# A change to a kernel

A Trainium2 kernel in raw Bass. Each change is traced through the code before it is run; then its result is given, and at the end why.

## The inputs

From the reference program:

~~~python
kernel_name = 'mk_adaln_d1_jaxref_r8_2db6c0'
_drawn_inputs = setup_inputs
def setup_inputs(seed: int=0):
    np.random.seed(seed)
    _w = jnp.asarray
    def _L0_attn_setup():
        import jax, jax.numpy as jnp
        import numpy as np
        BH = 32
        BW = 32
        key = jax.random.key(seed)
        k1, k2, k3, k4 = jax.random.split(key, 4)
        B, S, K, N = (2, 256, 512, 512)
        data = jax.random.normal(k1, (B, S, K), dtype=jnp.float32)
        weight = jax.random.normal(k2, (N, K), dtype=jnp.float32) * 0.02
        bias = jax.random.normal(k3, (N,), dtype=jnp.float32) * 0.02
        Nb, Kb = (N // BH, K // BW)
        block_on = jax.random.uniform(k4, (Nb, Kb)) < 0.3
        mask = jnp.repeat(jnp.repeat(block_on, BH, axis=0), BW, axis=1).astype(jnp.int32)
        return {'data': data, 'mask': mask, 'weight': weight, 'bias': bias}
    _L0_attn_in = _L0_attn_setup()
    def _L0_ffn_setup():
        import jax, jax.numpy as jnp
        import numpy as np
        DIM = 512
        HID = 1376
        R = 16
        SCALING = 32.0 / 16.0
        def _lora_linear(x, w, a, b):
            base = jnp.einsum('bsd,od->bso', x, w)
            low = jnp.einsum('bsr,or->bso', jnp.einsum('bsd,rd->bsr', x, a), b)
            return base + low * SCALING
        key = jax.random.key(seed)
        ks = jax.random.split(key, 10)
        s_in = 1.0 / np.sqrt(DIM)
        s_hid = 1.0 / np.sqrt(HID)
        return {'x': jax.random.normal(ks[0], (4, 256, DIM), jnp.float32), 'w1': jax.random.normal(ks[1], (HID, DIM), jnp.float32) * s_in, 'w3': jax.random.normal(ks[2], (HID, DIM), jnp.float32) * s_in, 'w2': jax.random.normal(ks[3], (DIM, HID), jnp.float32) * s_hid, 'lora_A1': jax.random.normal(ks[4], (R, DIM), jnp.float32) * s_in, 'lora_B1': jax.random.normal(ks[5], (HID, R), jnp.float32) * 0.02, 'lora_A3': jax.random.normal(ks[6], (R, DIM), jnp.float32) * s_in, 'lora_B3': jax.random.normal(ks[7], (HID, R), jnp.float32) * 0.02, 'lora_A2': jax.random.normal(ks[8], (R, HID), jnp.float32) * s_hid, 'lora_B2': jax.random.normal(ks[9], (DIM, R), jnp.float32) * 0.02}
    _L0_ffn_in = _L0_ffn_setup()
    _L0_c = _w((lambda *s: np.random.randn(*s).astype(np.float32) * 0.05)(2, 512))
    _L0_wmod = _w((lambda *s: np.random.randn(*s).astype(np.float32) * 0.05)(512, 6 * 512) * 512 ** (-0.5))
    _d = {'L0_attn_data': _L0_attn_in['data'], 'L0_attn_mask': _L0_attn_in['mask'], 'L0_attn_weight': _L0_attn_in['weight'], 'L0_attn_bias': _L0_attn_in['bias'], 'L0_ffn_w1': _L0_ffn_in['w1'], 'L0_ffn_w3': _L0_ffn_in['w3'], 'L0_ffn_w2': _L0_ffn_in['w2'], 'L0_ffn_lora_A1': _L0_ffn_in['lora_A1'], 'L0_ffn_lora_B1': _L0_ffn_in['lora_B1'], 'L0_ffn_lora_A3': _L0_ffn_in['lora_A3'], 'L0_ffn_lora_B3': _L0_ffn_in['lora_B3'], 'L0_ffn_lora_A2': _L0_ffn_in['lora_A2'], 'L0_ffn_lora_B2': _L0_ffn_in['lora_B2'], 'L0_c': _L0_c, 'L0_wmod': _L0_wmod}
    _x0 = _d['L0_attn_data']
    _d['L0_attn_data'] = jax.random.normal(jax.random.fold_in(jax.random.key(seed), 1), (2, 512, 512), dtype=_x0.dtype)
    del _x0
    return _d
def setup_inputs(seed=0):
    import zlib
    import numpy as np
    out = dict(_drawn_inputs(seed))
    spreads = {}
    factors = {'L0_attn_bias': 8.0}
    for name, (base, spread) in spreads.items():
        noise = np.random.default_rng([zlib.crc32(name.encode()), seed]).standard_normal(out[name].shape)
        drawn = base * np.exp(spread * noise) if base else spread * noise
        out[name] = jnp.asarray(drawn.astype(out[name].dtype))
    for name, factor in factors.items():
        out[name] = (out[name] * factor).astype(out[name].dtype)
    return out
~~~

## The kernel

This version passes the check below. Parts that the changes do not touch are left out, as marked.

~~~python
from contextlib import ExitStack
import numpy as np
import concourse.bass as bass
from concourse import mybir
P = 128
ALU = mybir.AluOpType
ACT = mybir.ActivationFunctionType
AX = mybir.AxisListType
F32 = mybir.dt.float32
F32R = mybir.dt.float32r
I32 = mybir.dt.int32
B, S, D, HID, R = 2, 512, 512, 1376, 16
BLOCK = 32
SCALING = 32.0 / 16.0
EPS = 1e-05
GATE_MIN = 0.25
KT = D // P
T = S // P
TILES = B * T
NORMS = 2 * TILES
HT = -(-HID // P)
WIDTH = [min(P, HID - j * P) for j in range(HT)]
NB = D // BLOCK
HALF = D // 2
SLOTS = 4
EARLY_TILES = 2
WARM_MATMULS = 10
RANKS = 4 * R
QUAD = 32
SHIFT_A, SCALE_A, GATE_A, SHIFT_F, SCALE_F, GATE_F = range(6)
A2_COLS = -(-HT // 2) * P
LORA_B2, LORA_B13 = 0, 2 * D
# ... lines 33 to 54 stand in the diff
            jobs.append(("turn", STEP_TURN[s]))
# ... lines 56 to 62 stand in the diff
    with ExitStack() as ctx:
        def sb(name, shape, dt=F32, at=ctx):
            return at.enter_context(nc.sbuf_tensor(name, shape, dt))
        def sem(name):
            return ctx.enter_context(nc.semaphore(name))
        xt = sb("xt", [P, B, T, D])
        ht_hi = [sb(f"ht_hi{b}", [P, KT, S], F32R) for b in range(B)]
        ht_lo = [sb(f"ht_lo{b}", [P, KT, S], F32R) for b in range(B)]
        work = sb("work", [P, T, D])
# ... lines 72 to 75 left out
        gate_row = sb("gate_row", [P, D])
        gates_f = sb("gates_f", [P, HALF])
        parts = sb("parts", [P, LORA_COLS], F32R)
        b13 = sb("b13", [P, 2, P], F32R)
        shift = sb("shift", [P, 2, KT, B])
# ... lines 81 to 89 stand in the diff
                up_lo.append(sb(f"w13_lo{j}", [P, KT, 2, WIDTH[j]], F32R, at))
                down_hi.append(sb(f"w2_hi{j}", [P, D], F32R, at))
                down_lo.append(sb(f"w2_lo{j}", [P, D], F32R, at))
        up_hi, up_lo, down_hi, down_lo = [], [], [], []
        weight_tiles(range(EARLY_TILES), ctx)
        with ExitStack() as early:
            mask_sb = sb("mask_sb", [P, KT, D], I32, at=early)
            wa = sb("wa", [P, KT, D], at=early)
            mask_part = sb("mask_part", [P, KT * NB], at=early)
            block_on = sb("block_on", [P, KT * NB], at=early)
            ct = sb("ct", [P, KT, B], at=early)
            silu_c = sb("silu_c", [P, KT, 2, QUAD], at=early)
# ... lines 102 to 108 stand in the diff
            ones = sb("ones", [P, P], F32R, at=early)
            mid = sb("mid", [P, 2, D], at=early)
            hbuf = sb("hbuf", [P, 2, S], at=early)
            const = sb("const", [P, CONST_COLS], at=early)
# ... lines 113 to 118 stand in the diff
        side = [ctx.enter_context(nc.psum_tensor(f"side{n}", [P, 512], F32)) for n in range(2)]
        c_loaded = sem("c_loaded")
        const_loaded = sem("const_loaded")
# ... lines 122 to 126 left out
        wmod_a_loaded = [sem(f"wmod_a_loaded{k}") for k in range(KT)]
        wmod_ga_loaded = sem("wmod_ga_loaded")
        wmod_f_loaded = sem("wmod_f_loaded")
# ... lines 130 to 134 left out
        silu_c_ready = sem("silu_c_ready")
        bias_cleared = sem("bias_cleared")
# ... lines 137 to 143 stand in the diff
        mask_summed = sem("mask_summed")
        mask_out = sem("mask_out")
        block_on_ready = sem("block_on_ready")
# ... lines 147 to 152 stand in the diff
        cols_ready = sem("cols_ready")
        gate_out = sem("gate_out")
# ... lines 155 to 166 stand in the diff
        low_by_pool = sem("low_by_pool")
        low_by_dve = sem("low_by_dve")
        attn_out = sem("attn_out")
        attn_gated = sem("attn_gated")
        x1_by_pool = sem("x1_by_pool")
        x1_by_dve = sem("x1_by_dve")
        b13_ready = sem("b13_ready")
        merge_out = sem("merge_out")
        merged = sem("merged")
# ... lines 176 to 184 left out
        down_gated = sem("down_gated")
        x2_by_pool = sem("x2_by_pool")
# ... lines 187 to 190 left out
        def weight_parts(r):
            j, n = divmod(r, 3)
            if n < 2:
                half = slice(n * KT // 2, (n + 1) * KT // 2)
                src = raw[:, r % SLOTS, 0:KT * WIDTH[j]].rearrange("p (k m n) -> p k m n", k=KT // 2, m=2)
                return src, up_hi[j][:, half], up_lo[j][:, half]
            return raw[0:WIDTH[j], r % SLOTS], down_hi[j][0:WIDTH[j]], down_lo[j][0:WIDTH[j]]
        def lora_place(n):
# ... lines 199 to 205 stand in the diff
        def x1_done(n):
            by_pool = sum(m in X1_POOL for m in range(n + 1))
            return (x1_by_pool, by_pool) if n in X1_POOL else (x1_by_dve, n + 1 - by_pool)
        def x2_done(n):
            by_pool = sum(m in X2_POOL for m in range(n + 1))
# ... lines 211 to 218 stand in the diff
            def load_x(b):
                for t in range(T):
                    sp.dma_start(xt[:, b, t], x_rows[b, :, t]).then_inc(x_loaded[b][t], 16)
            def load_attention(k):
                sp.dma_start(mask_sb[:, k], mask[:, k]).then_inc(mask_loaded[k], 16)
                sp.dma_start(wa[:, k], weight[:, k]).then_inc(wa_loaded[k], 16)
            def load_lora(n):
                lo, hi = LORA_CUTS[n]
                if n == LORA_EARLY:
# ... lines 228 to 254 stand in the diff
            sp.wait_ge(stored, 16 * TILES)
# ... lines 256 to 272 stand in the diff
                pool.wait_ge(high_ready, q + 1)
                if q < CHUNKS:
                    pool.wait_ge(h_ready, q + 1)
                    src, tile = hbuf[:, q % 2], (slice(None), k)
                else:
                    src = work[:, k].rearrange("p (k s) -> p k s", k=KT)
                    tile = (slice(None), slice(None), slice(k * P, (k + 1) * P))
                nc.gpsimd.tensor_tensor(ht_lo[b][tile], src, f32(ht_hi[b][tile]), ALU.subtract
# ... lines 281 to 304 stand in the diff
                nc.gpsimd.tensor_tensor(xt[:, b, t], mid[:, n % 2], xt[:, b, t], ALU.add).then_inc(x1_by_pool, 1)
            def add_x2(n):
# ... lines 307 to 350 stand in the diff
            low(13)
            spread(6)
            low(14)
            spread(7)
            low(15)
# ... lines 356 to 366 stand in the diff
            act.dma_start(ct[:], c).then_inc(c_loaded, 16)
            act.dma_start(const[:], consts).then_inc(const_loaded, 16)
            for row in range(2):
                act.dma_start(bias_raw[row * QUAD:row * QUAD + 1], bias[row:row + 1]).then_inc(bias_loaded, 16)
# ... lines 371 to 373 left out
            nc.scalar.activation(silu_c[:, :, 1, 0:1], ct[:, :, 1:2], ACT.Silu).then_inc(silu_c_ready, 1)
            act.wait_ge(bias_loaded, 32)
            act.wait_ge(bias_cleared, 1)
# ... lines 377 to 406 stand in the diff
                        work[:, t, k * P:(k + 1) * P], src[:, k * P:(k + 1) * P], ACT.Identity,
                        bias=shift[:, second, k, b:b + 1], scale=one_plus[:, second, k, b:b + 1])
                last.then_inc(h_ready, 1)
# ... lines 410 to 413 left out
            def weight_high(r):
                act.wait_ge(merged, r + 1)
                src, dst, _ = weight_parts(r)
                nc.scalar.activation(dst, src, ACT.Copy).then_inc(w_high_ready, 1)
            def gate_abs(n):
                act.wait_ge(gate_out, n + 1)
                if n:
                    act.wait_ge(gates_ready, 1)
                nc.scalar.activation(g[:, 0:HALF], gate_bank(n)[:, 0:HALF], ACT.Abs, scale=2.0
                                     ).then_inc(gate_abs_ready, 1)
            def lora_high(n):
                lo, hi = LORA_CUTS[n]
                act.wait_ge(lora_loaded[n], 16)
                nc.scalar.activation(parts[:, lo:hi], lora_place(n), ACT.Copy).then_inc(parts_high_ready, 1)
# ... lines 428 to 453 stand in the diff
                more = s + 1 < HT
# ... lines 455 to 473 left out
        def _(dve):
            nc.vector.memset(f32(ht_lo[1][:, 0]), 1.0).then_inc(warm_ready, 1)
            def moment(n):
                i, t = divmod(n, T)
                b, second = PASSES[i]
                if second:
                    dve.wait_ge(*x1_done(T * b + t))
                else:
                    dve.wait_ge(x_loaded[b][t], 16)
                if n >= 2:
                    dve.wait_ge(moments_ready, n - 1)
                nc.vector.bn_stats(stats[:, n % 2], xt[:, b, t]).then_inc(stats_ready, 1)
                dve.wait_ge(stats_ready, n + 1)
                nc.vector.bn_aggr(moments[:, n], stats[:, n % 2]).then_inc(moments_ready, 1)
            def norm(n):
                i, t = divmod(n, T)
                b, _ = PASSES[i]
                dve.wait_ge(rstd_ready, n + 1)
                if i:
# ... lines 493 to 498 stand in the diff
                dve.wait_ge(high_ready, q + 1)
# ... lines 500 to 510 stand in the diff
                nc.vector.tensor_reduce(mask_part[:, k * NB:(k + 1) * NB],
                                        mask_sb[:, k].rearrange("p (n c) -> p n c", c=BLOCK),
                                        AX.X, ALU.add).then_inc(mask_summed, 1)
# ... lines 514 to 520 stand in the diff
                tile = wa[:, k].rearrange("p (n c) -> p n c", c=BLOCK)
                nc.vector.tensor_tensor(tile, tile, block_on[:, blocks].unsqueeze(2).broadcast_to([P, NB, BLOCK]),
                                        ALU.mult).then_inc(wa_masked, 1)
# ... lines 524 to 526 left out
            def gates_of(n):
                dst = (gates_a, gates_f)[n]
                dve.wait_ge(gate_abs_ready, n + 1)
                nc.vector.tensor_scalar(dst[:], gate_bank(n)[:, 0:HALF], 0.0, -0.5, ALU.is_ge, ALU.add
                                        ).then_inc(gate_sign_ready, 1)
                dve.wait_ge(gate_sign_ready, n + 1)
                nc.vector.scalar_tensor_tensor(dst[:], g[:, 0:HALF], 2 * GATE_MIN, dst[:], ALU.max, ALU.mult
# ... lines 534 to 550 stand in the diff
                nc.vector.tensor_tensor(xt[:, b, t], mid[:, n % 2], xt[:, b, t], ALU.add).then_inc(x1_by_dve, 1)
            def merge(r):
                src, _, _ = weight_parts(r)
                rows = WIDTH[r // 3] if r % 3 == 2 else P
                cols = D if r % 3 == 2 else KT * WIDTH[r // 3]
# ... lines 556 to 562 stand in the diff
                dve.wait_ge(w_high_ready, r + 1)
                nc.vector.tensor_tensor(low_part, src, f32(high), ALU.subtract).then_inc(w_ready, 1)
# ... lines 565 to 571 stand in the diff
                if n in X2_POOL:
                    return
                dve.wait_ge(down_gated, n + 1)
# ... lines 575 to 636 stand in the diff
            for s in range(B * HT):
# ... lines 638 to 652 left out
                if more:
                    merge(3 * (s + 1) + 2)
                dve.wait_ge(g_high_ready, s + 1)
# ... lines 656 to 670 stand in the diff
            for n in range(T, TILES):
                down_end(n)
        @block.tensor
        def _(pe):
            def free_side(job):
# ... lines 676 to 678 left out
                else:
# ... lines 680 to 682 left out
                    elif kind == "turn":
                        pe.wait_ge(h_ready, CHUNKS + index + 1)
                    else:
                        pe.wait_ge(merged, index + 1)
# ... lines 687 to 701 stand in the diff
                    last = nc.tensor.transpose(dst[:, t * P:(t + 1) * P], work[:, t, k * P:(k + 1) * P], ident[:])
# ... lines 703 to 722 stand in the diff
            def gate_rows(n, dst):
# ... lines 724 to 741 stand in the diff
                    for t in range(T):
                        if b:
                            pe.wait_ge(attn_gated, t + 1)
# ... lines 745 to 766 left out
                for t in range(T):
                    nc.tensor.matmul(acc[t][:], ht_lo[b][:, k, t * P:(t + 1) * P], wa_hi[k][:], start=False, stop=False)
# ... lines 769 to 775 stand in the diff
                        at = LORA_A13 + (n * KT // 2 + k) * P
                        last = nc.tensor.matmul(dst[:, k * 2 * w:(k + 1) * 2 * w], parts[:, at:at + P],
# ... lines 778 to 797 left out
            def down(s, t):
# ... lines 799 to 807 left out
                last = nc.tensor.matmul(acc[t][:], lo, down_hi[j][0:w], start=False, stop=(j == HT - 1))
                if j == HT - 1:
                    last.then_inc(down_out, 1)
# ... lines 811 to 865 stand in the diff
                if s == HT:
                    pe.wait_ge(high_ready, CHUNKS + T)
                    pe.wait_ge(low_by_pool, CHUNKS + T - len(LOW_DVE))
# ... lines 869 to 888 left out
def launch_inputs(x, mask, weight, bias, w1, w3, w2, a1, b1, a3, b3, a2, b2, c, wmod):
    def by_feature(m):
        return m.reshape(KT, P, -1).transpose(1, 0, 2)
    ffn = np.zeros((3 * HT, P, D), np.float32)
# ... lines 893 to 898 left out
    lora = np.zeros((P, LORA_COLS), np.float32)
    for n, (a, b) in enumerate(((a1, b1), (a3, b3))):
        rows = slice(n * RANKS, (n + 1) * RANKS)
# ... lines 902 to 905 left out
        at = LORA_A2 + (j // 2) * P
        lora[(j % 2) * RANKS:(j % 2 + 1) * RANKS, at:at + w] = stack(a2[:, j * P:j * P + w])
    p = np.arange(P)
    consts = np.zeros((P, CONST_COLS), np.float32)
# ... lines 910 to 914 left out
    return {
        "x": x.reshape(B * S, D),
        "mask": by_feature(mask.T),
        "weight": by_feature(weight.T),
        "bias": np.tile(bias, (2, 1)),
# ... lines 920 to 925 stand in the diff
    }
# ... lines 927 to 941 left out
    build(nc, out=out, **args)
    return run_bass_kernel_spmd(nc, [arrays], core_ids=[0]).results[0]["out"]
~~~

## The check

Each version is built for the chip and then run in the instruction-level simulator with its race detector on. The run must end, and the outputs must be finite and agree with the reference within bounds. A version can fail by a data race, a semaphore race, a deadlock, NaN or inf, wrong values, a read of memory that it has not written, or a refusal by the build. The simulator fills memory that was never written with NaN and refuses most reads of bytes that still belong to an earlier tile. The race detector takes semaphore waits and drains, with what follows from them, as order. Queue order serves between TensorE's matmuls and transposes, except in the row-tile case below; on another engine it does not order a compute instruction's write after an earlier compute instruction's read, whatever the distance. It also counts as data races, when nothing orders them, two engines on one PSUM bank and 32-partition quadrant, reads included; two matmuls from different row tiles of one tiling mode into one bank and quadrant; and two Pool instructions in which different Q7 cores both read or both write the same 16 partitions, the cores being counted from each operand's start partition. A wait on an engine's compute instruction covers its earlier compute instructions. Most reads of SBUF or PSUM bytes last written under another tensor's name are refused, padding included.

## Change 1, to the kernel above

~~~diff
--- before.py
+++ after.py
@@ -33,22 +33,24 @@
 LORA_A13 = LORA_B13 + HID
 LORA_A2 = LORA_A13 + D
 LORA_COLS = LORA_A2 + A2_COLS
-LORA_EARLY = 2
-LORA_CUTS = [(LORA_B2, LORA_B13 + 2 * P), (LORA_A13, LORA_A2 + P),
+LORA_EARLY = 3
+LORA_CUTS = [(LORA_B13, LORA_B13 + 2 * P), (LORA_A13, LORA_A2 + P), (LORA_B2, LORA_B13),
              (LORA_B13 + 2 * P, LORA_A13), (LORA_A2 + P, LORA_COLS)]
+LORA_A = (1, 4)
 LORA_RAW = sum(hi - lo for lo, hi in LORA_CUTS[0:LORA_EARLY])
 BLOCK_ONES, KEEP_B, KEEP_A = 0, P, P + 1
 HALF_ON = P + 2
 CONST_COLS = P + 4
 PASSES = [(0, 0), (1, 0), (0, 1), (1, 1)]
 CHUNKS = 12
-LOW_DVE = (5, 7, 9, 11)
-X1_POOL = (0, 2, 4, 5, 6, 7)
+LOW_DVE = (0, 8, 9, 10, 11)
+X1_POOL = (1, 3, 4, 5, 6, 7)
 X2_POOL = (0, 1, 2, T, T + 2)
 STEP_TURN = {3: 0, 4: 1, 5: 2, 6: 3}
 MERGES = [("merge", r) for r in range(3 * HT)]
+FIRST_MERGES = 2
 def side_jobs():
-    jobs = [("gate", 1), *MERGES[0:3]]
+    jobs = [("gate", 1), MERGES[2]]
     for s in range(HT):
         jobs += MERGES[3 * (s + 1):3 * (s + 2)]
         if s in STEP_TURN:
@@ -56,7 +58,7 @@
     return jobs
 SIDE_JOBS = side_jobs()
 SIDE = {job: n for n, job in enumerate(SIDE_JOBS)}
-def build(nc, x, mask, weight, bias, ffn, lora, c, wmod, identity, consts, out):
+def build(nc, x, mask, weight, bias, ffn, lora, c, wmod_a, wmod, identity, consts, out):
     x_rows = x.rearrange("(b p t) d -> b p t d", b=B, p=P)
     out_rows = out.rearrange("b (p t) d -> b p t d", p=P)
     wmod_rows = wmod.rearrange("(k p) n -> p k n", p=P)
@@ -81,9 +83,10 @@
         one_plus = sb("one_plus", [P, 2, KT, B])
         stats = sb("stats", [P, 2, 6])
         moments = sb("moments", [P, NORMS, 2])
-        var_eps = sb("var_eps", [P, NORMS])
         rstd = sb("rstd", [P, NORMS])
-        factors = sb("factors", [P, 3])
+        exponent = sb("exponent", [P, T])
+        centre = sb("centre", [P, T])
+        half_on = sb("half_on", [P, 2])
         def weight_tiles(js, at):
             for j in js:
                 up_hi.append(sb(f"w13_hi{j}", [P, KT, 2, WIDTH[j]], F32R, at))
@@ -102,7 +105,8 @@
             bias_raw = sb("bias_raw", [QUAD + 1, D], at=early)
             mod_rows = sb("mod_rows", [P, HALF], at=early)
             gates_a = sb("gates_a", [P, HALF], at=early)
-            wmod_sb = sb("wmod_sb", [P, KT, 6 * D], at=early)
+            wmod_a_sb = sb("wmod_a_sb", [P, KT, KT, 2, P], at=early)
+            wmod_sb = sb("wmod_sb", [P, KT, 4 * D], at=early)
             wa_hi = [sb(f"wa_hi{k}", [P, D], F32R, at=early) for k in range(KT)]
             wa_lo = [sb(f"wa_lo{k}", [P, D], F32R, at=early) for k in range(KT)]
             bias_parts = sb("bias_parts", [P, D], F32R, at=early)
@@ -113,6 +117,7 @@
             lora_raw = sb("lora_raw", [P, LORA_RAW], at=early)
             ident = sb("ident", [P, P], at=early)
         weight_tiles(range(EARLY_TILES, HT), ctx)
+        gate_row_a = [mask_sb[:, b].bitcast(F32) for b in range(B)]
         acc = [ctx.enter_context(nc.psum_tensor(f"acc{t}", [P, D], F32)) for t in range(T)]
         up_a = ctx.enter_context(nc.psum_tensor("up_a", [P, S], F32))
         up_b = ctx.enter_context(nc.psum_tensor("up_b", [P, S], F32))
@@ -137,7 +142,6 @@
         bias_high_ready = sem("bias_high_ready")
         bias_ready = sem("bias_ready")
         ones_ready = sem("ones_ready")
-        exponent_ready = sem("exponent_ready")
         half_on_ready = sem("half_on_ready")
         parts_high_ready = sem("parts_high_ready")
         parts_ready = sem("parts_ready")
@@ -147,6 +151,8 @@
         wa_masked = sem("wa_masked")
         wa_high_ready = sem("wa_high_ready")
         wa_ready = sem("wa_ready")
+        col_a_out = sem("col_a_out")
+        col_a_ready = sem("col_a_ready")
         mod_out = sem("mod_out")
         mod_rows_ready = sem("mod_rows_ready")
         cols_out = sem("cols_out")
@@ -155,12 +161,15 @@
         gate_abs_ready = sem("gate_abs_ready")
         gate_sign_ready = sem("gate_sign_ready")
         gates_ready = sem("gates_ready")
-        gate_row_ready = sem("gate_row_ready")
+        gate_row_loaded = [[sem(f"gate_row_loaded{n}_{b}") for b in range(B)] for n in range(2)]
         stats_ready = sem("stats_ready")
         moments_ready = sem("moments_ready")
+        exponent_ready = sem("exponent_ready")
         variance_ready = sem("variance_ready")
         rstd_ready = sem("rstd_ready")
+        centre_ready = sem("centre_ready")
         normed = sem("normed")
+        normed_by_act = sem("normed_by_act")
         turned = sem("turned")
         h_ready = sem("h_ready")
         high_ready = sem("high_ready")
@@ -199,7 +208,11 @@
             start = sum(hi - lo for lo, hi in LORA_CUTS[n // LORA_EARLY * LORA_EARLY:n])
             return lora_raw[:, start:start + LORA_CUTS[n][1] - LORA_CUTS[n][0]]
         def turn_bank(q):
-            return (side[0], side[1], up_a)[q % 3] if q < 2 * KT else (up_a, up_b)[q % 2]
+            return side[q % 2] if q < 2 * KT else (up_a, up_b)[q % 2]
+        def merge_bank(r):
+            return (up_a, up_b)[r] if r < FIRST_MERGES else side[SIDE[("merge", r)] % 2]
+        def norm_done(i, t):
+            return (normed_by_act, t + 1) if i == 1 else (normed, T * (i - (i > 1)) + t + 1)
         def low_done(q):
             by_dve = sum(n in LOW_DVE for n in range(q + 1))
             return (low_by_dve, by_dve) if q in LOW_DVE else (low_by_pool, q + 1 - by_dve)
@@ -211,8 +224,13 @@
             return (x2_by_pool, by_pool) if n in X2_POOL else (x2_by_dve, n + 1 - by_pool)
         def gate_bank(n):
             return side[SIDE[("gate", 1)] % 2] if n else up_b
-        def mask_bank(k):
-            return up_b if k else acc[1]
+        def load_gates(queue, n, b):
+            dst = gate_row if n else gate_row_a[b]
+            for half in range(2):
+                row = (2 * b + half) * QUAD
+                queue.dma_start(dst[:, half * HALF:(half + 1) * HALF],
+                                (gates_a, gates_f)[n][row:row + 1].unsqueeze(1).broadcast_to([1, P, HALF])
+                                ).then_inc(gate_row_loaded[n][b], 16)
         block = ctx.enter_context(nc.Block())
         @block.sync
         def _(sp):
@@ -228,27 +246,30 @@
                     sp.wait_ge(parts_ready, LORA_EARLY)
                 sp.dma_start(lora_place(n), lora[:, lo:hi]).then_inc(lora_loaded[n], 16)
             def load_mod(lo, hi, loaded):
-                sp.dma_start(wmod_sb[:, :, lo * D:hi * D], wmod_rows[:, :, lo * D:hi * D]).then_inc(loaded, 16)
+                sp.dma_start(wmod_sb[:, :, (lo - GATE_A) * D:(hi - GATE_A) * D], wmod_rows[:, :, lo * D:hi * D]
+                             ).then_inc(loaded, 16)
             load_x(0)
-            load_attention(0)
             for k in range(KT):
-                sp.dma_start(wmod_sb[:, k, 0:GATE_A * D], wmod_rows[:, k, 0:GATE_A * D]).then_inc(wmod_a_loaded[k], 16)
-            for k in range(1, KT):
+                sp.dma_start(wmod_a_sb[:, k], wmod_a[k]).then_inc(wmod_a_loaded[k], 16)
                 load_attention(k)
+            load_mod(GATE_A, SHIFT_F, wmod_ga_loaded)
             load_x(1)
-            load_mod(GATE_A, SHIFT_F, wmod_ga_loaded)
-            for n in range(LORA_EARLY):
-                load_lora(n)
             load_mod(SHIFT_F, GATE_F, wmod_f_loaded)
+            load_lora(0)
+            load_lora(1)
             for r in range(3 * HT):
-                if r == 3:
+                if r == 2:
                     load_mod(GATE_F, GATE_F + 1, wmod_gf_loaded)
+                    load_lora(2)
                 elif r == 4:
                     for n in range(LORA_EARLY, len(LORA_CUTS)):
                         load_lora(n)
                 if r >= SLOTS:
                     sp.wait_ge(w_ready, r - SLOTS + 1)
                 sp.dma_start(raw[:, r % SLOTS], ffn[r]).then_inc(raw_loaded[r % SLOTS], 16)
+            for b in range(B):
+                sp.wait_ge(*((down_gated, T) if b else (gates_ready, 2)))
+                load_gates(sp, 1, b)
             for n in range(TILES):
                 sp.wait_ge(*x2_done(n))
                 sp.dma_start(out_rows[n // T, :, n % T], xt[:, n // T, n % T]).then_inc(stored, 16)
@@ -256,17 +277,17 @@
         @block.gpsimd
         def _(pool):
             nc.gpsimd.memset(silu_c[:], 0.0).then_inc(silu_c_cleared, 1)
-            nc.gpsimd.memset(factors[:, 0:1], -0.5).then_inc(exponent_ready, 1)
+            nc.gpsimd.memset(exponent[:], -0.5).then_inc(exponent_ready, 1)
             nc.gpsimd.memset(f32(bias_parts[:]), 0.0).then_inc(bias_cleared, 1)
             nc.gpsimd.memset(f32(ones[:]), 1.0).then_inc(ones_ready, 1)
-            pool.wait_ge(exponent_ready, 1)
-            def root(i):
-                pool.wait_ge(moments_ready, i + 1)
-                nc.gpsimd.tensor_scalar(var_eps[:, i:i + 1], moments[:, i, 1:2], EPS, None,
-                                        ALU.add).then_inc(variance_ready, 1)
-                pool.wait_ge(variance_ready, i + 1)
-                nc.gpsimd.tensor_tensor(rstd[:, i:i + 1], var_eps[:, i:i + 1], factors[:, 0:1],
-                                        ALU.pow).then_inc(rstd_ready, 1)
+            def root(n, count):
+                pool.wait_ge(moments_ready, n + count)
+                at = slice(n, n + count)
+                nc.gpsimd.tensor_scalar(rstd[:, at], moments[:, at, 1], EPS, None, ALU.add
+                                        ).then_inc(variance_ready, count)
+                pool.wait_ge(variance_ready, n + count)
+                nc.gpsimd.tensor_tensor(rstd[:, at], rstd[:, at], exponent[:, 0:count], ALU.pow
+                                        ).then_inc(rstd_ready, count)
             def low(q):
                 i, k = divmod(q, KT)
                 b, _ = PASSES[i]
@@ -281,24 +302,14 @@
                                         ).then_inc(low_by_pool, 1)
             def spread(j):
                 w = WIDTH[j]
-                pool.wait_ge(parts_ready, LORA_EARLY if j < 2 else len(LORA_CUTS))
+                pool.wait_ge(parts_ready, 1 if j < 2 else len(LORA_CUTS))
                 pool.wait_ge(half_on_ready, 1)
                 if j:
                     pool.wait_ge(merge_out, 3 * (j - 1) + 2)
                 for n in range(2):
                     nc.gpsimd.tensor_scalar(b13[:, n, 0:w],
                                             f32(parts[:, LORA_B13 + j * P:LORA_B13 + j * P + w]),
-                                            factors[:, 1 + n:2 + n], None, ALU.mult).then_inc(b13_ready, 1)
-            def spread_gates(n, b, ended):
-                pool.wait_ge(*ended)
-                pool.wait_ge(gates_ready, n + 1)
-                if b or n:
-                    pool.wait_ge(*((down_gated, T) if n and b else (attn_gated, T * (B * n + b))))
-                for half in range(2):
-                    row = (2 * b + half) * QUAD
-                    nc.gpsimd.partition_broadcast(gate_row[:, half * HALF:(half + 1) * HALF],
-                                                  (gates_a, gates_f)[n][row:row + 1]).then_inc(gate_row_ready, 1)
-                    pool.wait_ge(gate_row_ready, 2 * (B * n + b) + half + 1)
+                                            half_on[:, n:n + 1], None, ALU.mult).then_inc(b13_ready, 1)
             def add_x1(n):
                 b, t = divmod(n, T)
                 pool.wait_ge(attn_gated, n + 1)
@@ -307,44 +318,35 @@
                 b, t = divmod(n, T)
                 pool.wait_ge(down_gated, n + 1)
                 nc.gpsimd.tensor_tensor(xt[:, b, t], work[:, t], xt[:, b, t], ALU.add).then_inc(x2_by_pool, 1)
-            for i in range(T):
-                root(i)
+            pool.wait_ge(ones_ready, 1)
+            pool.wait_ge(exponent_ready, 1)
+            root(0, 2)
+            root(2, 2)
             pool.wait_ge(rstd_ready, T)
             pool.wait_ge(bias_high_ready, 2)
             nc.gpsimd.tensor_tensor(bias_parts[QUAD:QUAD + 1], bias_raw[QUAD:QUAD + 1],
                                     f32(bias_parts[QUAD:QUAD + 1]), ALU.subtract).then_inc(bias_ready, 1)
             pool.wait_ge(bias_ready, 1)
-            low(0)
-            low(1)
-            low(2)
-            root(4)
-            root(5)
-            low(3)
-            root(6)
-            root(7)
-            spread_gates(0, 0, (rstd_ready, 2 * T))
-            low(4)
-            add_x1(0)
-            add_x1(2)
-            low(6)
-            root(8)
-            root(9)
-            root(10)
-            root(11)
+            for q in range(1, KT):
+                low(q)
+            root(T, T)
+            low(KT)
+            add_x1(1)
+            low(KT + 1)
+            add_x1(3)
             spread(0)
-            spread_gates(0, 1, (b13_ready, 2))
-            low(8)
+            root(2 * T, 2)
+            root(2 * T + 2, 2)
+            low(KT + 2)
+            low(KT + 3)
+            for n in range(T, TILES):
+                if n in X1_POOL:
+                    add_x1(n)
             spread(1)
-            low(10)
-            for n in range(T, 2 * T):
-                add_x1(n)
-            spread_gates(1, 0, (x1_by_pool, len(X1_POOL)))
             spread(2)
-            root(12)
-            root(13)
+            root(3 * T, 2)
+            root(3 * T + 2, 2)
             spread(3)
-            root(14)
-            root(15)
             spread(4)
             low(12)
             spread(5)
@@ -356,11 +358,9 @@
             spread(8)
             spread(9)
             spread(10)
-            for n in (0, 1, 2):
-                add_x2(n)
-            spread_gates(1, 1, (x2_by_pool, 3))
-            for n in (T, T + 2):
-                add_x2(n)
+            for n in range(TILES):
+                if n in X2_POOL:
+                    add_x2(n)
         @block.scalar
         def _(act):
             act.dma_start(ident[:], identity).then_inc(ident_loaded, 16)
@@ -377,30 +377,41 @@
             for row in range(2):
                 at = slice(row * QUAD, row * QUAD + 1)
                 nc.scalar.activation(bias_parts[at], bias_raw[at], ACT.Copy).then_inc(bias_high_ready, 1)
-            def mod_evacuate(n):
-                act.wait_ge(mod_out, n + 1)
-                if n:
-                    act.wait_ge(cols_out, n)
+            def mod_evacuate():
+                act.wait_ge(mod_out, 1)
                 nc.scalar.activation(mod_rows[:], up_b[:, 0:HALF], ACT.Copy).then_inc(mod_rows_ready, 1)
-            def modulate(q):
+            def norm(t):
+                act.wait_ge(centre_ready, 1)
+                act.wait_ge(turned, KT)
+                nc.scalar.activation(work[:, t], xt[:, 1, t], ACT.Identity, bias=centre[:, t:t + 1],
+                                     scale=rstd[:, T + t:T + t + 1]).then_inc(normed_by_act, 1)
+            def columns_of(q):
+                i, k = divmod(q, KT)
+                b, second = PASSES[i]
+                return shift[:, second, k, b:b + 1], one_plus[:, second, k, b:b + 1]
+            def high(q):
                 i, k = divmod(q, KT)
                 b, second = PASSES[i]
                 act.wait_ge(turned, q + 1)
-                act.wait_ge(cols_ready, second + 1)
                 if second:
+                    act.wait_ge(cols_ready, 1)
                     act.wait_ge(attn_out, T * (b + 1))
-                src = turn_bank(q)
-                scale, bias_col = one_plus[:, second, k, b:b + 1], shift[:, second, k, b:b + 1]
-                nc.scalar.activation(ht_hi[b][:, k], src[:], ACT.Identity, bias=bias_col, scale=scale
+                else:
+                    act.wait_ge(col_a_ready, k + 1)
+                bias_col, scale = columns_of(q)
+                nc.scalar.activation(ht_hi[b][:, k], turn_bank(q)[:], ACT.Identity, bias=bias_col, scale=scale
                                      ).then_inc(high_ready, 1)
+            def whole(q):
+                act.wait_ge(high_ready, q + 1)
                 if q >= 2:
                     act.wait_ge(*low_done(q - 2))
-                nc.scalar.activation(hbuf[:, q % 2], src[:], ACT.Identity, bias=bias_col, scale=scale
+                bias_col, scale = columns_of(q)
+                nc.scalar.activation(hbuf[:, q % 2], turn_bank(q)[:], ACT.Identity, bias=bias_col, scale=scale
                                      ).then_inc(h_ready, 1)
             def modulate_tile(t):
                 b, second = PASSES[3]
                 act.wait_ge(turned, CHUNKS + t + 1)
-                act.wait_ge(cols_ready, 2)
+                act.wait_ge(cols_ready, 1)
                 src = side[SIDE[("turn", t)] % 2]
                 for k in range(KT):
                     last = nc.scalar.activation(
@@ -428,26 +439,40 @@
             def masked_weight_high(k):
                 act.wait_ge(wa_masked, k + 1)
                 nc.scalar.activation(wa_hi[k][:], wa[:, k], ACT.Copy).then_inc(wa_high_ready, 1)
+            high(0)
             masked_weight_high(0)
-            mod_evacuate(0)
-            modulate(0)
-            modulate(1)
+            whole(0)
             masked_weight_high(1)
-            modulate(2)
+            high(1)
+            whole(1)
             masked_weight_high(2)
-            modulate(3)
+            high(2)
+            whole(2)
+            gate_abs(0)
             masked_weight_high(3)
-            lora_high(0)
-            lora_high(1)
-            gate_abs(0)
+            high(3)
+            whole(3)
+            for b in range(B):
+                act.wait_ge(gates_ready, 1)
+                load_gates(act, 0, b)
+            for t in range(T):
+                norm(t)
             for q in range(KT, 2 * KT):
-                modulate(q)
-            mod_evacuate(1)
+                high(q)
+                whole(q)
+                if q == KT:
+                    lora_high(0)
+                    lora_high(1)
+                elif q == KT + 1:
+                    mod_evacuate()
+                elif q == KT + 2:
+                    weight_high(0)
+                    weight_high(1)
             gate_abs(1)
-            weight_high(0)
-            weight_high(1)
+            lora_high(2)
             for q in range(2 * KT, 3 * KT):
-                modulate(q)
+                high(q)
+                whole(q)
             weight_high(2)
             for s in range(B * HT):
                 w = WIDTH[s % HT]
@@ -493,6 +518,10 @@
                     dve.wait_ge(turned, KT * i)
                 nc.vector.tensor_scalar(work[:, t], xt[:, b, t], moments[:, n, 0:1], rstd[:, n:n + 1],
                                         ALU.subtract, ALU.mult).then_inc(normed, 1)
+            def centres():
+                dve.wait_ge(rstd_ready, 2 * T)
+                nc.vector.scalar_tensor_tensor(centre[:], moments[:, T:2 * T, 0], -1.0, rstd[:, T:2 * T],
+                                               ALU.mult, ALU.mult).then_inc(centre_ready, 1)
             def low(q):
                 i, k = divmod(q, KT)
                 b, _ = PASSES[i]
@@ -500,11 +529,17 @@
                 dve.wait_ge(h_ready, q + 1)
                 nc.vector.tensor_tensor(ht_lo[b][:, k], hbuf[:, q % 2], f32(ht_hi[b][:, k]), ALU.subtract
                                         ).then_inc(low_by_dve, 1)
-            def columns(n):
-                dve.wait_ge(cols_out, n + 1)
+            def columns_a(k):
+                dve.wait_ge(col_a_out, k + 1)
+                at = k * 2 * B
+                nc.vector.tensor_copy(shift[:, 0, k], up_b[:, at:at + B])
+                nc.vector.tensor_scalar(one_plus[:, 0, k], up_b[:, at + B:at + 2 * B], 1.0, None, ALU.add
+                                        ).then_inc(col_a_ready, 1)
+            def columns_f():
+                dve.wait_ge(cols_out, 1)
                 src = up_b[:, 0:HALF].rearrange("p (c v h b) -> p v h c b", c=2, v=2, h=2)
-                nc.vector.tensor_copy(shift[:, n].rearrange("p (h c) b -> p h c b", h=2), src[:, 0, :, :, 0:B])
-                nc.vector.tensor_scalar(one_plus[:, n].rearrange("p (h c) b -> p h c b", h=2), src[:, 1, :, :, 0:B],
+                nc.vector.tensor_copy(shift[:, 1].rearrange("p (h c) b -> p h c b", h=2), src[:, 0, :, :, 0:B])
+                nc.vector.tensor_scalar(one_plus[:, 1].rearrange("p (h c) b -> p h c b", h=2), src[:, 1, :, :, 0:B],
                                         1.0, None, ALU.add).then_inc(cols_ready, 1)
             def mask_sum(k):
                 dve.wait_ge(mask_loaded[k], 16)
@@ -514,7 +549,7 @@
             def mask_weight(k):
                 blocks = slice(k * NB, (k + 1) * NB)
                 dve.wait_ge(mask_out, k + 1)
-                nc.vector.tensor_scalar(block_on[:, blocks], mask_bank(k)[:, blocks], 0.0, None, ALU.is_gt
+                nc.vector.tensor_scalar(block_on[:, blocks], up_a[:, blocks], 0.0, None, ALU.is_gt
                                         ).then_inc(block_on_ready, 1)
                 dve.wait_ge(block_on_ready, k + 1)
                 dve.wait_ge(wa_loaded[k], 16)
@@ -534,17 +569,17 @@
                                                ).then_inc(gates_ready, 1)
             def lora_part(n):
                 lo, hi = LORA_CUTS[n]
-                keep = KEEP_A if n % 2 else KEEP_B
+                keep = KEEP_A if n in LORA_A else KEEP_B
                 dve.wait_ge(parts_high_ready, n + 1)
                 nc.vector.scalar_tensor_tensor(parts[:, lo:hi], f32(parts[:, lo:hi]), const[:, keep:keep + 1],
                                                lora_place(n), ALU.mult, ALU.add).then_inc(parts_ready, 1)
             def attn_gate(n):
                 b, t = divmod(n, T)
                 dve.wait_ge(attn_out, n + 1)
-                dve.wait_ge(gate_row_ready, 2 * (b + 1))
+                dve.wait_ge(gate_row_loaded[0][b], 32)
                 if n >= 2:
                     dve.wait_ge(*x1_done(n - 2))
-                nc.vector.tensor_tensor(mid[:, n % 2], acc[t][:], gate_row[:], ALU.mult).then_inc(attn_gated, 1)
+                nc.vector.tensor_tensor(mid[:, n % 2], acc[t][:], gate_row_a[b], ALU.mult).then_inc(attn_gated, 1)
             def add_x1(n):
                 b, t = divmod(n, T)
                 dve.wait_ge(attn_gated, n + 1)
@@ -556,7 +591,7 @@
                 dve.wait_ge(raw_loaded[r % SLOTS], 16 * (r // SLOTS + 1))
                 dve.wait_ge(merge_out, r + 1)
                 w = raw[0:rows, r % SLOTS, 0:cols]
-                nc.vector.scalar_tensor_tensor(w, side[SIDE[("merge", r)] % 2][0:rows, 0:cols], SCALING, w,
+                nc.vector.scalar_tensor_tensor(w, merge_bank(r)[0:rows, 0:cols], SCALING, w,
                                                ALU.mult, ALU.add).then_inc(merged, 1)
             def weight_low(r):
                 src, high, low_part = weight_parts(r)
@@ -565,7 +600,7 @@
             def down_end(n):
                 b, t = divmod(n, T)
                 dve.wait_ge(down_out, n + 1)
-                dve.wait_ge(gate_row_ready, 2 * (B + b + 1))
+                dve.wait_ge(gate_row_loaded[1][b], 32)
                 if b:
                     dve.wait_ge(*x2_done(n - T))
                 nc.vector.tensor_tensor(work[:, t], acc[t][:], gate_row[:], ALU.mult).then_inc(down_gated, 1)
@@ -575,62 +610,54 @@
                 nc.vector.tensor_tensor(xt[:, b, t], work[:, t], xt[:, b, t], ALU.add).then_inc(x2_by_dve, 1)
             moment(0)
             moment(1)
+            moment(2)
             norm(0)
-            moment(2)
             norm(1)
             moment(3)
+            mask_sum(0)
             norm(2)
-            mask_sum(0)
             norm(3)
+            columns_a(0)
             mask_weight(0)
-            dve.wait_ge(const_loaded, 16)
-            nc.vector.tensor_copy(factors[:, 1:3], const[:, HALF_ON:HALF_ON + 2]).then_inc(half_on_ready, 1)
+            mask_sum(1)
             masked_weight_low(0)
-            columns(0)
-            mask_sum(1)
+            columns_a(1)
             mask_weight(1)
+            low(0)
             mask_sum(2)
             masked_weight_low(1)
+            columns_a(2)
             mask_weight(2)
             mask_sum(3)
             masked_weight_low(2)
+            columns_a(3)
             mask_weight(3)
+            gates_of(0)
             masked_weight_low(3)
-            moment(4)
-            moment(5)
-            norm(4)
-            moment(6)
-            norm(5)
-            moment(7)
-            norm(6)
-            norm(7)
+            for n in range(T, 2 * T):
+                moment(n)
+            dve.wait_ge(const_loaded, 16)
+            nc.vector.tensor_copy(half_on[:], const[:, HALF_ON:HALF_ON + 2]).then_inc(half_on_ready, 1)
+            centres()
+            for n in range(T):
+                attn_gate(n)
+                if n not in X1_POOL:
+                    add_x1(n)
             lora_part(0)
-            gates_of(0)
             lora_part(1)
-            low(5)
-            attn_gate(0)
-            attn_gate(1)
-            add_x1(1)
-            attn_gate(2)
-            attn_gate(3)
-            add_x1(3)
-            moment(8)
-            moment(9)
-            norm(8)
-            moment(10)
-            norm(9)
-            moment(11)
-            low(7)
-            norm(10)
-            norm(11)
-            columns(1)
-            gates_of(1)
+            for n in range(2 * T, 3 * T):
+                moment(n)
+            for n in range(2 * T, 3 * T):
+                norm(n)
+            columns_f()
             merge(0)
             merge(1)
             weight_low(0)
             weight_low(1)
-            low(9)
-            low(11)
+            gates_of(1)
+            for q in range(2 * KT, 3 * KT):
+                low(q)
+            lora_part(2)
             merge(2)
             for n in range(T, 2 * T):
                 attn_gate(n)
@@ -656,15 +683,12 @@
                 nc.vector.tensor_tensor(g_lo[s % 2][0:w], g[0:w], f32(g_hi[s % 2][0:w]),
                                         ALU.subtract).then_inc(g_low_ready, 1)
                 if s == 1:
-                    moment(12)
-                    moment(13)
-                    norm(12)
-                    moment(14)
-                    norm(13)
-                elif s == 2:
-                    moment(15)
-                    norm(14)
-                    norm(15)
+                    for n in range(3 * T, 4 * T):
+                        moment(n)
+                if s in (1, 2):
+                    n = 3 * T + 2 * (s - 1)
+                    norm(n)
+                    norm(n + 1)
                 if s == HT:
                     for n in range(T):
                         down_end(n)
@@ -687,15 +711,12 @@
                 return side[n % 2]
             def turn(q):
                 i, k = divmod(q, KT)
-                pe.wait_ge(normed, T * (i + 1))
-                if i < 2:
-                    if q >= 3:
-                        pe.wait_ge(h_ready, q - 2)
-                elif q == 2 * KT:
-                    pe.wait_ge(h_ready, 2 * KT - 2)
+                pe.wait_ge(*norm_done(i, T - 1))
+                if q == 2 * KT:
+                    pe.wait_ge(merged, 1)
                 elif q == 2 * KT + 1:
-                    pe.wait_ge(cols_ready, 2)
-                else:
+                    pe.wait_ge(merged, FIRST_MERGES)
+                elif q >= 2:
                     pe.wait_ge(h_ready, q - 1)
                 dst = turn_bank(q)
                 for t in range(T):
@@ -703,20 +724,30 @@
                 last.then_inc(turned, 1)
             def turn_tile(t):
                 dst = free_side(("turn", t))
-                pe.wait_ge(normed, 3 * T + t + 1)
+                pe.wait_ge(*norm_done(3, t))
                 for k in range(KT):
                     last = nc.tensor.transpose(dst[:, k * P:(k + 1) * P], work[:, t, k * P:(k + 1) * P], ident[:])
                 last.then_inc(turned, 1)
-            def mod_chunk(n, k):
-                vectors = (SHIFT_F, SCALE_F) if n else (SHIFT_A, SCALE_A)
-                for q in range(4):
-                    at = vectors[q // 2] * D + q % 2 * HALF
-                    last = nc.tensor.matmul(up_b[q * QUAD:(q + 1) * QUAD, 0:HALF], silu_c[:, k, 0],
-                                            wmod_sb[:, k, at:at + HALF], start=(k == 0), stop=(k == KT - 1))
-                if k == KT - 1:
-                    last.then_inc(mod_out, 1)
-            def columns(n):
-                pe.wait_ge(mod_rows_ready, n + 1)
+            def mod_column(k):
+                pe.wait_ge(wmod_a_loaded[k], 16)
+                if k:
+                    pe.wait_ge(col_a_ready, k)
+                for v in range(2):
+                    at = (2 * k + v) * B
+                    for i in range(KT):
+                        last = nc.tensor.matmul(up_b[:, at:at + B], wmod_a_sb[:, k, i, v], silu_c[:, i, 0, 0:B],
+                                                start=(i == 0), stop=(i == KT - 1))
+                last.then_inc(col_a_out, 1)
+            def mod_rows_f():
+                pe.wait_ge(wmod_f_loaded, 16)
+                for k in range(KT):
+                    for q in range(4):
+                        at = ((SHIFT_F, SCALE_F)[q // 2] - GATE_A) * D + q % 2 * HALF
+                        last = nc.tensor.matmul(up_b[q * QUAD:(q + 1) * QUAD, 0:HALF], silu_c[:, k, 0],
+                                                wmod_sb[:, k, at:at + HALF], start=(k == 0), stop=(k == KT - 1))
+                last.then_inc(mod_out, 1)
+            def columns_f():
+                pe.wait_ge(mod_rows_ready, 1)
                 for c in range(2):
                     last = nc.tensor.transpose(up_b[:, c * P:(c + 1) * P], mod_rows[:, c * P:(c + 1) * P], ident[:])
                 last.then_inc(cols_out, 1)
@@ -724,18 +755,16 @@
                 vector = GATE_F if n else GATE_A
                 for k in range(KT):
                     for q in range(4):
-                        at = vector * D + q % 2 * HALF
+                        at = (vector - GATE_A) * D + q % 2 * HALF
                         last = nc.tensor.matmul(dst[q * QUAD:(q + 1) * QUAD, 0:HALF], silu_c[:, k, q // 2],
                                                 wmod_sb[:, k, at:at + HALF], start=(k == 0), stop=(k == KT - 1))
                 last.then_inc(gate_out, 1)
             def mask_blocks(k):
                 blocks = slice(k * NB, (k + 1) * NB)
                 pe.wait_ge(mask_summed, k + 1)
-                if k == 1:
-                    pe.wait_ge(cols_ready, 1)
-                elif k:
+                if k:
                     pe.wait_ge(block_on_ready, k)
-                nc.tensor.matmul(mask_bank(k)[:, blocks], const[:, BLOCK_ONES:BLOCK_ONES + P], mask_part[:, blocks],
+                nc.tensor.matmul(up_a[:, blocks], const[:, BLOCK_ONES:BLOCK_ONES + P], mask_part[:, blocks],
                                  start=True, stop=True).then_inc(mask_out, 1)
             def attention(b, k):
                 if k == 0:
@@ -769,7 +798,13 @@
             def merge(r):
                 j, n = divmod(r, 3)
                 w = WIDTH[j]
-                dst = free_side(("merge", r))
+                if r == 0:
+                    pe.wait_ge(block_on_ready, KT)
+                elif r == 1:
+                    pe.wait_ge(cols_ready, 1)
+                else:
+                    free_side(("merge", r))
+                dst = merge_bank(r)
                 if n < 2:
                     pe.wait_ge(b13_ready, 2 * (j + 1))
                     for k in range(KT // 2):
@@ -811,55 +846,51 @@
             pe.wait_ge(warm_ready, 1)
             for _ in range(WARM_MATMULS):
                 nc.tensor.matmul(acc[0][:], ht_lo[1][:, 0, 0:P], ht_lo[1][:, 0], start=True, stop=True)
+            pe.wait_ge(silu_c_ready, 2)
+            mod_column(0)
             pe.wait_ge(const_loaded, 16)
             mask_blocks(0)
-            pe.wait_ge(silu_c_ready, 2)
-            for k in range(KT - 1):
-                pe.wait_ge(wmod_a_loaded[k], 16)
-                mod_chunk(0, k)
             pe.wait_ge(ident_loaded, 16)
             turn(0)
             turn(1)
-            turn(2)
-            pe.wait_ge(wmod_a_loaded[KT - 1], 16)
-            mod_chunk(0, KT - 1)
-            columns(0)
+            mod_column(1)
             mask_blocks(1)
             pe.wait_ge(ones_ready, 1)
             pe.wait_ge(bias_ready, 1)
-            pe.wait_ge(block_on_ready, 1)
             attention(0, 0)
+            turn(2)
+            mod_column(2)
             mask_blocks(2)
+            attention(0, 1)
             turn(3)
-            attention(0, 1)
+            mod_column(3)
             mask_blocks(3)
-            attention(0, 2)
-            pe.wait_ge(block_on_ready, KT)
+            pe.wait_ge(col_a_ready, KT)
             pe.wait_ge(wmod_ga_loaded, 16)
             gate_rows(0, up_b)
+            attention(0, 2)
+            attention(0, 3)
             turn(4)
             turn(5)
+            pe.wait_ge(gates_ready, 1)
+            mod_rows_f()
+            attention(1, 0)
             turn(6)
-            attention(0, 3)
-            attention(1, 0)
-            pe.wait_ge(gates_ready, 1)
-            pe.wait_ge(wmod_f_loaded, 16)
-            for k in range(KT):
-                mod_chunk(1, k)
+            columns_f()
+            attention(1, 1)
+            pe.wait_ge(parts_ready, 2)
+            merge(0)
             turn(7)
-            columns(1)
-            attention(1, 1)
             attention(1, 2)
+            merge(1)
+            attention(1, 3)
             pe.wait_ge(wmod_gf_loaded, 16)
             gate_rows(1, free_side(("gate", 1)))
-            pe.wait_ge(parts_ready, LORA_EARLY)
-            merge(0)
-            merge(1)
             turn(8)
             turn(9)
-            attention(1, 3)
             turn(10)
             turn(11)
+            pe.wait_ge(parts_ready, LORA_EARLY)
             merge(2)
             for s in range(B * HT):
                 more = s + 1 < HT
@@ -920,6 +951,7 @@
         "ffn": ffn,
         "lora": lora,
         "c": by_feature(c.T),
+        "wmod_a": wmod[:, 0:GATE_A * D].reshape(KT, P, GATE_A, KT, P).transpose(3, 1, 0, 2, 4),
         "wmod": wmod,
         "identity": np.eye(P, dtype=np.float32),
         "consts": consts,
~~~

### Trace

1. The diff, hunk by hunk.
- LoRA cuts: three early cuts, `LORA_A = (1, 4)`. New `LOW_DVE`, `X1_POOL`, `FIRST_MERGES`, side jobs.
- `wmod_a` input.
- SBUF: `exponent`, `centre`, `half_on` replace `var_eps` and `factors`; `wmod_a_sb` is added and `wmod_sb` is cut to 4*D; `gate_row_a` is a view of `mask_sb`.
- Semaphores: `col_a_out`, `col_a_ready`, `gate_row_loaded`, `centre_ready`, `normed_by_act`.
- Helpers: `turn_bank`, `merge_bank`, `norm_done`, `load_gates`.
- SP: new load order and the second gate loads.
- Pool: paired roots, no `partition_broadcast`.
- ACT: `high`/`whole` split, `norm(t)` for batch 1.
- DVE: `columns_a`, `columns_f`, `centres`.
- PE: `mod_column`, masks in `up_a`, merges 0 and 1 in `up_a`/`up_b`.

2. Space. `wmod_sb` was 4*3072*4 = 49152 bytes; it is now 32768 plus `wmod_a_sb` 4*4*2*128*4 = 16384, the same total. `LORA_RAW` was 1280+640 = 1920 and is 256+640+1024 = 1920. The small columns shrink. Cuts 3 and 4 take 1120+640 = 1760 columns of `lora_raw`, inside 1920.

3. Layout of `wmod_a`. `reshape(KT, P, 2, KT, P).transpose(3, 1, 0, 2, 4)` gives [k, p, i, v, n]. `wmod_a_sb[:, k, i, v]` is 128x128 of contraction block i, vector v, feature block k. The output is [feature, batch] in `up_b[:, 4k+2v : +2]`. `columns_a` reads `at:at+2` as shift and `at+2:at+4` as scale. Values agree. The v=1 group opens after the v=0 group ended, so clearing its bits costs nothing, as the Trainium skill's PSUM page says only bits are cleared.

4. `up_b` between PE and DVE. `mod_column(k)` waits `col_a_ready` k, so DVE's reads of k-1 ended. `gate_rows(0, up_b)` waits `col_a_ready` 4; `mod_rows_f` waits `gates_ready` 1; `columns_f` waits `mod_rows_ready`; `merge(1)` waits `cols_ready` 1; `turn(9)` waits `merged` 2. `up_a`: `mask_blocks(k)` waits `block_on_ready` k, `merge(0)` waits 4, `turn(8)` waits `merged` 1. No same-bank pair is loose.

5. Side banks. `turn(2)` reuses side0 after `h_ready` 1, and `whole(0)` is the last reader. For q=7, `h_ready` 6 covers q=5. The last turns are q=6 on side0 and q=7 on side1. `gate 1` is side job 0, `merge 2` job 1. The start of `free_side` is left out; for `merge(2)` the preceding `turn(10)` already waited `h_ready` 9, and for gate 1 the old scheme also ended on q=6 in side0. Side-job parity is unchanged, since the prefix shrank from 4 to 2.

6. Does the early schedule block? PE `mod_column(0)`, `mask_blocks(0)`, turns 0 and 1; DVE `columns_a(0)`, `mask_weight(0)`; ACT `high(0)`, weight 0, `whole(0)`. DVE `masked_weight_low(0)` needs only ACT weight 0. PE `mask_blocks(1)` comes before `attention(0, 0)`, which needs DVE `low(0)`, placed after `mask_weight(1)`. ACT `gate_abs(0)` needs `gate_rows(0)`, which needs `columns_a(3)`, after `masked_weight_low(2)`; ACT weight 2 is already issued. `gates_of(0)` precedes `masked_weight_low(3)`, whose ACT half follows `gate_abs(0)`. It runs.

7. Middle schedule. Pool `root(4, 4)` needs `moments_ready` 8, with nothing in front on DVE but step 6's work. `centres()` waits `rstd_ready` 8, ACT `norm` waits it and `turned` 4, PE `turn(4)` waits `normed_by_act` 4. DVE `norm(8)` needs `turned` 8, so `turn(7)`, which follows PE `merge(0)`, needing `parts_ready` 2 and `b13_ready` 2. Both lora parts precede the moments on DVE, and `spread(0)` precedes `root(8, 2)`. `turn(7)` needs `h_ready` 6, issued on ACT before the q=6 `weight_high`. `merge(1)` follows `attention(1, 2)`, needing Pool `low(6)` after `root(10, 2)`; moments 8..11 precede the norms. No cycle.

8. Are `work` and statistics safe? ACT writes `work` after turns 0..3, DVE `norm(8)` after turns 4..7, which waited for the ACT norms. `norm_done(2, 3)` is 8 and `norm_done(3, t)` is 8+t+1, matching four plus four DVE norms. The in-place `rstd` pow waits `variance_ready` n+count; increments of 2 or 4 bring the thresholds to the same totals. The Trainium skill does not say a compute increment above 1 is refused.

9. `gate_row_a` in `mask_sb`. The DMA waits `gates_ready` 1, raised after `mask_sum(3)` on DVE, so all mask reads ended. `attn_gate` waits 32, both halves. Late weight tiles may reuse these bytes; `weight_high(6)` waits `merged` 7, and DVE issues `attn_gate(7)` before `merge(3)`. The view keeps the same tensor name.

10. `load_gates` shape. The source is [1, 128, 256] with a zero step, the destination [128, 256]; element counts agree. The DMA page allows a repeating source, and dim 0 stays one partition. Whether the builder insists on equal rank is not printed.

11. `gate_row` for the feed-forward. SP loads b=0 after all 33 `ffn` loads; r=32 needs `w_ready` 29, reached before s == HT, where `down_end(0)` first needs the row. b=1 waits `down_gated` 4, closing the overwrite.

12. `mid`, x1 and low counts. `x1_done(0)` is DVE 1, `x1_done(2)` DVE 2, `x1_done(3)` Pool 2; each is issued before its waiter. Pool lows 1..7 and 12..15 total 11 = 16-5. `hbuf`: `whole(10)` waits `low_done(8)` = DVE 2, and DVE's `low(8)` needs only `whole(8)`.

13. LoRA tail. `load_lora(3)` waits `parts_ready` 3, so all readers of the early raw are done; `merge(2)` waits 3 for B2. Spreads from 2 on wait 5; `lora_part(3)` and (4) are issued in lines left out, presumably by the same range. `root(14, 2)` before `spread(3)` needs only the moments of s == 1, while `spread(3)` serves s == 2.

14. Forecast: no printed fault. The riskiest access is the DMA into `mask_sb` as gate rows, closed by `gates_ready` 1 before and `merged` 7 after. Residual risks are the rank of that DMA and the unseen LoRA lines.

Verdict before the run: it passes the check (chance of passing: 83 in 100).

### Result

The version passed the check.

## Why change 1 passed

A near version deadlocked:

~~~text
DeadlockException: Deadlock detected!
simulate(): machine quiescent with 35 timeline(s) still parked — deadlock:
  core 0 I-1412: parked on SemWait { wait: SyncWait { sync_type: semaphore, id: 180, ant_name: Some("attn_gated"), wait_mode: sem_ge_imm, wait_value: Some(4), wait_reg: None }, receive_overhead_ns: 29 }
  core 0 I-200: parked on SemWait { wait: SyncWait { sync_type: semaphore, id: 145, ant_name: Some("parts_ready"), wait_mode: sem_ge_imm, wait_value: Some(1), wait_reg: None }, receive_overhead_ns: 8 }
[cut]
~~~

From that version to this one:

~~~diff
--- before.py
+++ after.py
@@ -331,9 +331,9 @@
                 low(q)
             root(T, T)
-            spread(0)
             low(KT)
             add_x1(1)
             low(KT + 1)
             add_x1(3)
+            spread(0)
             root(2 * T, 2)
             root(2 * T + 2, 2)
@@ -637,12 +637,11 @@
             for n in range(T, 2 * T):
                 moment(n)
+            dve.wait_ge(const_loaded, 16)
+            nc.vector.tensor_copy(half_on[:], const[:, HALF_ON:HALF_ON + 2]).then_inc(half_on_ready, 1)
+            centres()
             for n in range(T):
                 attn_gate(n)
                 if n not in X1_POOL:
                     add_x1(n)
-                if n == 0:
-                    centres()
-            dve.wait_ge(const_loaded, 16)
-            nc.vector.tensor_copy(half_on[:], const[:, HALF_ON:HALF_ON + 2]).then_inc(half_on_ready, 1)
             lora_part(0)
             lora_part(1)
~~~

The order that could most easily have broken is Pool against DVE around the first residual adds. DVE `attn_gate(3)` waits `x1_done(1)`, which is `x1_by_pool` 1, raised by Pool `add_x1(1)`. DVE issues `lora_part(0)` only after that loop. Pool `spread(0)` waits `parts_ready` 1, raised by `lora_part(0)`. Pool therefore has to issue `add_x1(1)` before `spread(0)`, and the passing version does: `low(KT)`, `add_x1(1)`, `low(KT + 1)`, `add_x1(3)`, `spread(0)`.

The near version issued `spread(0)` before `low(KT)`. That closes a cycle: `spread(0)` waits for `lora_part(0)`, which is queued behind `attn_gate(3)`, which waits for `add_x1(1)`, which is queued behind `spread(0)`. I-200, parked on `parts_ready` 1, is likely that Pool wait. I-1412, parked on `attn_gated` 4, is likely the PE wait in `attention(1, 0)` at t = 3, a victim of `attn_gate(3)` never running.

The second hunk moves `centres()` and the `half_on` copy earlier. Going by the code it neither makes nor breaks this cycle, since `parts_ready` alone holds `spread(0)`; that hunk alone was not run. The deciding rule comes from the code: each engine's in-order stream and its semaphore waits. The message confirms the deadlock.

On a chip. No chip run of this version is shown, and a pass in the simulator leaves that open.

The trace in hindsight. The forecast was right, but its reasons only partly reach the deciding order. Step 7 came nearest: it placed both LoRA parts ahead of the later moments and checked `spread(0)` against `root(8, 2)`. It did not follow `attn_gate(3)` to Pool. Step 12 lists `x1_done(0)`, `x1_done(2)` and `x1_done(3)`, but leaves out `x1_done(1)`, Pool count 1, the wait on which the near version deadlocked.

Step 5 rested partly on the left-out start of `free_side`, and step 13 on a guess, "presumably by the same range". The pass settles for the checker the rank doubt of step 10, the increments above 1 of step 8 and the unseen LoRA lines of step 13.

To carry over. When a change moves work between two in-order engine streams, take each blocking wait and list everything its producer's stream must finish first. Include cross-engine buffer-reuse waits such as `x1_done(n - 2)` inside a loop, for every n.
